# A change to a kernel

A Trainium2 kernel in Tile for eight cores. Each change is traced through the code before it is run; then its result is given, and at the end why.

## The inputs

From the reference program:

~~~python
kernel_name = 'mk_prb_d1_jaxref_r8_33caee'
~~~

The reference program's inputs, by name, type and shape, before any split over the cores:

~~~text
L0_attn_x: bfloat16 [1, 2048, 128]
L0_attn_Wq: bfloat16 [128, 128]
L0_attn_bq: bfloat16 [128]
L0_attn_Wk: bfloat16 [128, 128]
L0_attn_bk: bfloat16 [128]
L0_attn_Wv: bfloat16 [128, 128]
L0_attn_bv: bfloat16 [128]
L0_attn_Wo: bfloat16 [128, 128]
L0_attn_bo: bfloat16 [128]
L0_attn_U: bfloat16 [8, 8]
L0_attn_V: bfloat16 [8, 8]
L0_ffn_Wqkv: bfloat16 [6, 128, 3072]
L0_ffn_q_scale: bfloat16 [6, 64]
L0_ffn_k_scale: bfloat16 [6, 64]
L0_ffn_Wo: bfloat16 [6, 1024, 128]
L0_ffn_ln_g: bfloat16 [6, 128]
L0_ffn_ln_b: bfloat16 [6, 128]
L0_ffn_W1: bfloat16 [6, 128, 682]
L0_ffn_b1: bfloat16 [6, 682]
L0_ffn_W2: bfloat16 [6, 341, 128]
L0_ffn_b2: bfloat16 [6, 128]
~~~

## The kernel

This version passes the check below.

~~~python
import numpy as np
import ml_dtypes
from concourse import mybir
import concourse.bass as bass
F32 = mybir.dt.float32
BF = mybir.dt.bfloat16
I32 = mybir.dt.int32
AF = mybir.ActivationFunctionType
ALU = mybir.AluOpType
AX = mybir.AxisListType
PSUM = bass.MemoryType.PSUM
GRP = [list(range(8))]
NEG = -1.0e30
NL = 6
QK0_ORDER = "bbbbbb"
QK_ORDER = "habbaahahabbbabbaahbbhaaaaaaaa"
ATT_ORDER = "bbabababaaa"
N_QK = "EEMEEMEEMEEM"
N_ATT = "MEMEMEMEMEMEMEMEMEMEMM"
N_FFN = "EE"
N_FFN2 = "MM"
_SH = ("core_a", "core_b", "hbm")
def input_shard_spec():
    return {
        "L0_attn_Wq": (_SH, None),
        "L0_attn_bq": (_SH,),
        "L0_attn_Wk": (_SH, None),
        "L0_attn_bk": (_SH,),
        "L0_attn_Wv": (_SH, None),
    }
class _Pack:
    def __init__(self):
        self.n = 0
        self.parts = []
        self.loc = {}
    def add(self, name, arr):
        arr = np.asarray(arr, np.float32)
        full = np.zeros((128, arr.shape[1]), np.float32)
        full[: arr.shape[0]] = arr
        self.loc[name] = (self.n, arr.shape[1])
        self.parts.append(full)
        self.n += arr.shape[1]
    def array(self):
        return np.concatenate(self.parts, 1)
def _consts():
    b = _Pack()
    p = np.arange(128)
    b.add("ident", np.eye(128))
    q = p % 32
    kk = np.arange(64)
    ok = (kk[None] >= q[:, None]) & (kk[None] <= q[:, None] + 32)
    b.add("maskS", np.where(ok, 0.0, NEG))
    b.add("cmat", np.eye(128) - 1.0 / 128)
    b.add("ones", np.ones((128, 2)) / 128.0)
    b.add("bones", np.stack([p < 64, p >= 64], 1))
    R = np.zeros((8, 128))
    R[p % 8, p] = 1
    b.add("R", R)
    b.add("bmask", (p[:, None] // 8) == (np.arange(128)[None] // 8))
    bm2 = np.zeros((16, 4, 3, 8))
    for g in range(4):
        if g % 2 == 0:
            bm2[g * 4:g * 4 + 8, g] = 1
    b.add("bm2", bm2.reshape(16, -1))
    f = _Pack()
    half = np.arange(0, 64, 2.0)
    inv = 1.0 / 10000.0 ** (half / 64)
    base = (half + 25.6) / 89.6
    base = np.concatenate([base, base])
    inv = np.concatenate([inv, inv])
    sgn = np.where(np.arange(64) < 32, -1.0, 1.0)
    tb = np.zeros((128, 3, 4, 64))
    for t in range(3):
        pos = (p + 128 * t) if t < 2 else (p % 32 - 32)
        ang = pos[:, None] * inv[None]
        sc = base[None] ** (pos[:, None] / 16.0)
        tb[:, t, 0] = np.cos(ang) * sc * 8.0
        tb[:, t, 1] = np.cos(ang) / sc
        tb[:, t, 2] = sgn * np.sin(ang) * sc * 8.0
        tb[:, t, 3] = sgn * np.sin(ang) / sc
    f.add("tb", tb.reshape(128, -1))
    r = p % 32
    nm = np.zeros((128, 4))
    nm[:, 0] = np.where((r >= 17) & (r < 25), -1.0, 0.0)
    nm[:, 1] = np.where((r >= 9) & (r < 17), -1.0, 0.0)
    nm[:, 2] = (r == 0)
    f.add("nm", nm)
    cores = []
    for c in range(8):
        k = _Pack()
        okc = ok.copy()
        if c == 0:
            okc[:32, :32] = False
        k.add("maskS0", np.where(okc, 0.0, NEG))
        sx = np.zeros((128, 8, 128))
        if c > 0:
            sx[:, c - 1] = np.eye(128)
        k.add("selx", sx.reshape(128, -1))
        k.add("flag", np.full((128, 2), float(c > 0)))
        cores.append(k.array())
    return b, f, k.loc, np.stack(cores)
def kernel(tc, ins, outs):
    nc = tc.nc
    V, S, G, T = nc.vector, nc.scalar, nc.gpsimd, nc.tensor
    x = ins["L0_attn_x"][0]
    out = outs[0][0]
    bp, fp, kloc, karr = _consts()
    bt = nc.inline_tensor(bp.array().astype(ml_dtypes.bfloat16), name="cst_b")
    ft = nc.inline_tensor(fp.array().astype(np.float32), name="cst_f")
    idt = nc.inline_tensor(np.eye(128).astype(np.float32), name="cst_i")
    kt = nc.inline_tensor(karr.astype(ml_dtypes.bfloat16), name="cst_k")
    pid = nc.partition_id()
    prv = (pid + 7) % 8
    from contextlib import ExitStack
    with ExitStack() as es:
        cp = es.enter_context(tc.tile_pool(name="cst", bufs=1))
        wp = es.enter_context(tc.tile_pool(name="wts", bufs=1))
        sp = es.enter_context(tc.tile_pool(name="work", bufs=2))
        sp1 = es.enter_context(tc.tile_pool(name="work1", bufs=1))
        ap_ = es.enter_context(tc.tile_pool(name="awork", bufs=2))
        pb = es.enter_context(tc.tile_pool(name="psb", bufs=4, space=PSUM))
        pa = es.enter_context(tc.tile_pool(name="psa", bufs=1, space=PSUM))
        def bank(nm):
            return pb.tile([128, 512], F32, name=nm, tag="b")
        def bankb(nm):
            return pb.tile([128, 1024], BF, name=nm, tag="b")
        cb = cp.tile([128, bp.n], BF, name="cb")
        cf = cp.tile([128, fp.n], F32, name="cf")
        ck = cp.tile([128, karr.shape[2]], BF, name="ck")
        xo = cp.tile([128, 2, 128], BF, name="xo")
        xh = cp.tile([64, 128], BF, name="xh")
        idf = cp.tile([128, 128], F32, name="idf")
        nc.sync.dma_start(out=xo[:], in_=x[bass.ds(pid * 256, 256), :].rearrange("(t p) c -> p t c", p=128))
        nc.sync.dma_start(out=xh[:], in_=x[bass.ds(prv * 256 + 192, 64), :])
        nc.scalar.dma_start(out=idf[:], in_=idt[:, :])
        nc.scalar.dma_start(out=cb[:], in_=bt[:, :])
        def C(n, rows=128):
            o, w = bp.loc[n]
            return cb[0:rows, o:o + w]
        def CF(n, rows=128):
            o, w = fp.loc[n]
            return cf[0:rows, o:o + w]
        def CK(n):
            o, w = kloc[n]
            return ck[:, o:o + w]
        ident, identf = C("ident"), idf[:]
        Wqkv = [wp.tile([128, 3072], BF, name=f"wqkv{l}", tag="wqkv", bufs=2) for l in range(NL)]
        Wo = [wp.tile([128, 8, 128], BF, name=f"wo{l}") for l in range(NL)]
        W1 = [wp.tile([128, 682], BF, name=f"w1{l}") for l in range(NL)]
        W2 = [wp.tile([128, 3, 128], BF, name=f"w2{l}") for l in range(NL)]
        cols = wp.tile([128, 12, NL], BF, name="cols")
        sct = wp.tile([128, NL, 2, 64], BF, name="sct")
        nc.gpsimd.memset(cols[:], 0.0)
        SZ = [128, 128, 85]
        def load_w(l):
            if l == 0:
                for c in (0, 1, 2):
                    nc.sync.dma_start(out=Wqkv[l][:, c * 1024:c * 1024 + 1024], in_=ins["L0_ffn_Wqkv"][l, :, c * 1024:c * 1024 + 1024])
            else:
                nc.sync.dma_start(out=Wqkv[l][:], in_=ins["L0_ffn_Wqkv"][l])
        def load_r(l):
            nc.sync.dma_start(out=Wo[l][:], in_=ins["L0_ffn_Wo"][l].rearrange("(c p) o -> p c o", p=128))
            nc.sync.dma_start(out=W1[l][:], in_=ins["L0_ffn_W1"][l])
            nc.sync.dma_start(out=W2[l][:, 0:2, :], in_=ins["L0_ffn_W2"][l, 0:256, :].rearrange("(c p) o -> p c o", p=128))
            nc.sync.dma_start(out=W2[l][0:85, 2, :], in_=ins["L0_ffn_W2"][l, 256:341, :])
        def load_small():
            for j, n in ((0, "q"), (1, "k")):
                src = ins[f"L0_ffn_{n}_scale"][:, :].unsqueeze(0)
                nc.sync.dma_start(out=sct[:, :, j, :], in_=src.to_broadcast([128, NL, 64]))
        def load_cols():
            for i in range(2):
                for c in range(3):
                    o = 341 * i + 128 * c
                    nc.gpsimd.dma_start(out=cols[0:SZ[c], 3 * i + c, :], in_=ins["L0_ffn_b1"][:, o:o + SZ[c]].rearrange("l p -> p l"))
            for i, n in enumerate(("ln_g", "ln_b", "b2")):
                nc.gpsimd.dma_start(out=cols[:, 6 + i, :], in_=ins["L0_ffn_" + n].rearrange("l p -> p l"))
        wq = wp.tile([16, 3, 128], BF, name="wq")
        bqk = wp.tile([16, 2], BF, name="bqk")
        uv = wp.tile([8, 2, 8], BF, name="uv")
        wof = wp.tile([128, 128], BF, name="wof")
        bcol = wp.tile([128, 2], BF, name="bcol")
        xa = wp.tile([128, 16, 128], BF, name="xa")
        def load_a():
            for i, n in enumerate(("Wq", "Wk", "Wv")):
                nc.gpsimd.dma_start(out=wq[:, i, :], in_=ins["L0_attn_" + n][:, :])
            nc.gpsimd.dma_start(out=bqk[:, 0:1], in_=ins["L0_attn_bq"][:].unsqueeze(1))
            nc.gpsimd.dma_start(out=bqk[:, 1:2], in_=ins["L0_attn_bk"][:].unsqueeze(1))
            nc.gpsimd.dma_start(out=uv[:, 0, :], in_=ins["L0_attn_U"][:, :])
            nc.gpsimd.dma_start(out=uv[:, 1, :], in_=ins["L0_attn_V"][:, :])
        def load_a2():
            nc.gpsimd.dma_start(out=wof[:], in_=ins["L0_attn_Wo"][:, :])
            nc.gpsimd.dma_start(out=bcol[:, 0:1], in_=ins["L0_attn_bv"][:].unsqueeze(1))
            nc.gpsimd.dma_start(out=bcol[:, 1:2], in_=ins["L0_attn_bo"][:].unsqueeze(1))
        load_w(0)
        nc.sync.dma_start(out=cf[:], in_=ft[:, :])
        nc.sync.dma_start(out=ck[:], in_=kt[bass.ds(pid, 1)].rearrange("o p f -> (o p) f"))
        load_small()
        nc.sync.dma_start(out=xa[:], in_=x.rearrange("(t p) c -> p t c", p=128))
        load_a()
        load_r(0)
        load_cols()
        load_w(1)
        load_a2()
        for l in range(1, NL):
            load_r(l)
        for l in range(2, NL):
            load_w(l)
        def rsqrt(dst, s, np_, n, nm, iters=2, tg=""):
            y = sp.tile([128, n], F32, name=f"rsy{nm}", tag=f"rsy{n}{tg}")
            t = sp.tile([128, n], F32, name=f"rst{nm}", tag=f"rst{n}{tg}")
            V.tensor_scalar(y[0:np_].bitcast(I32), s.bitcast(I32), -0.5, float(0x5F3759DF), op0=ALU.mult, op1=ALU.add)
            for i in range(iters):
                V.scalar_tensor_tensor(t[0:np_], y[0:np_], -0.5, y[0:np_], op0=ALU.mult, op1=ALU.mult)
                V.tensor_tensor(t[0:np_], t[0:np_], s, op=ALU.mult)
                V.scalar_tensor_tensor(dst if i == iters - 1 else y[0:np_], t[0:np_], 1.5, y[0:np_], op0=ALU.add, op1=ALU.mult)
        def ln_tok(src, np_, n, dst, nm):
            mv = sp.tile([128, n, 2], F32, name=f"mv{nm}", tag=f"mv{nm}")
            st = sp.tile([128, n, 6], F32, name=f"st{nm}", tag=f"st{nm}")
            for i in range(n):
                V.bn_stats(st[0:np_, i, :], src[0:np_, i, :])
                V.bn_aggr(mv[0:np_, i, :], st[0:np_, i, :])
            ve = sp.tile([128, n], F32, name=f"ve{nm}", tag=f"ve{nm}")
            rs = sp.tile([128, n], F32, name=f"rr{nm}", tag=f"rr{nm}")
            V.tensor_scalar(ve[0:np_], mv[0:np_, :, 1], 1e-5, None, op0=ALU.add)
            rsqrt(rs[0:np_], ve[0:np_], np_, n, nm, 2, nm)
            for i in range(n):
                V.tensor_scalar(dst[0:np_, i, :], src[0:np_, i, :], mv[0:np_, i, 0:1], rs[0:np_, i:i + 1], op0=ALU.subtract, op1=ALU.mult)
        xno = cp.tile([128, 2, 128], F32, name="xno")
        ln_tok(xo, 128, 2, xno, "o")
        xhv = xh[:].unsqueeze(1)
        xnh = cp.tile([64, 1, 128], F32, name="xnh")
        ln_tok(xhv, 64, 1, xnh, "h")
        xT = sp.tile([128, 256], F32, name="xT0", tag="xT")
        p0 = bank("p0")
        for t in range(2):
            T.transpose(p0[:, t * 128:t * 128 + 128], xno[:, t, :], identf)
        T.transpose(p0[:, 256:320], xnh[:, 0, :], idf[0:64, 0:64])
        V.tensor_copy(xT[:], p0[:, 0:256])
        flag = cp.tile([128, 1], F32, name="flagf")
        V.tensor_copy(flag[:], CK("flag")[:, 0:1])
        hx0 = sp.tile([128, 34], F32, name="hx0")
        V.tensor_scalar(hx0[:, 0:33], p0[:, 256 + 31:256 + 64], flag[:], None, op0=ALU.mult)
        colf = cp.tile([128, 12, NL], F32, name="colf")
        b1f = cp.tile([128, 6, NL], F32, name="b1f")
        tabs = []
        for l in range(NL):
            tb = wp.tile([128, 3, 4, 64], BF, name=f"tb{l}")
            E = V if l == 0 else G
            tbc = CF("tb").rearrange("p (t j c) -> p t j c", t=3, j=4)
            E.tensor_tensor(tb[:, :, 0:2, :], tbc[:, :, 0:2, :], sct[:, l].unsqueeze(1).to_broadcast([128, 3, 2, 64]), op=ALU.mult)
            for i in range(2):
                E.tensor_tensor(tb[:, :, 2:4, 32 * i:32 * i + 32], tbc[:, :, 2:4, 32 * i:32 * i + 32],
                                sct[:, l, :, 32 - 32 * i:64 - 32 * i].unsqueeze(1).to_broadcast([128, 3, 2, 32]), op=ALU.mult)
            tabs.append(tb)
        def prep_b1():
            V.tensor_copy(colf[:], cols[:])
            V.tensor_copy(b1f[:], colf[:, 0:6, :])
            b1p = bank("b1p")
            for l in range(NL):
                for i in range(6):
                    off = 341 * (i // 3) + 128 * (i % 3)
                    n = SZ[i % 3]
                    T.matmul(b1p[0:n, l * 6 + i:l * 6 + i + 1], W1[l][:, off:off + n], cols[:, 7, l:l + 1], start=True, stop=True)
            for i in range(6):
                n = SZ[i % 3]
                pv_ = b1p[0:n, 0:36].rearrange("p (l i) -> p l i", l=NL)[:, :, i]
                V.tensor_tensor(b1f[0:n, i, :], pv_, colf[0:n, i, :], op=ALU.add)
        def exchange(mine, n, nm):
            return exchange_b(exchange_a(mine, n, nm), n, nm)
        def exchange_a(mine, n, nm):
            ev = sp.tile([128, 8, n], BF, name=f"ev{nm}", tag=f"ev{n}")
            with tc.collective(replica_groups=GRP, shared_outs=[ev[:]], sems=1) as cc:
                (recv,) = cc.sems
                cc.remote_dma_broadcast_einops(ev[:], mine[:], remote_sem=recv, repeat="R p f -> S p R f")
                cc.wait_inc(recv, 16, acquire=[ev[:]])
            return ev
        def exchange_b(ev, n, nm):
            hx = bank(f"hx{nm}")
            sx = CK("selx").rearrange("p (r c) -> p r c", r=8)
            for r in range(8):
                gate[nm[0]] = T.matmul(hx[:, 0:n], sx[:, r, :], ev[:, r, :], start=(r == 0), stop=(r == 7)).ins
            return hx
        def abank(nm):
            return pa.tile([128, 512], F32, name=nm, tag="ax", bufs=3)
        def amax(nm):
            return pa.tile([128, 512], F32, name=nm, tag="ax", bufs=3)
        wu = sp1.tile([128, 128], BF, name="wu")
        bvf = sp1.tile([128, 2], F32, name="bvf")
        YN = wp.tile([128, 16, 16], BF, name="YN")
        xhi = wp.tile([128, 2048], BF, name="xhi")
        ZQ = [wp.tile([128, 2, 512], BF, name=f"ZQ{g}") for g in range(4)]
        ZK = wp.tile([128, 2048], BF, name="ZK")
        zv = wp.tile([128, 16, 2, 128], BF, name="zv")
        BU = sp1.tile([128, 16, 8], BF, name="BU")
        BV = sp1.tile([128, 16, 8], BF, name="BV")
        def a_setup():
            pr = abank("prep")
            T.matmul(pr[:, 0:16], C("R", 8), uv[:].rearrange("p a b -> p (a b)"), start=True, stop=True)
            rep = sp1.tile([128, 2, 8], BF, name="rep")
            V.tensor_copy(rep[:], pr[:, 0:16].rearrange("p (a b) -> p a b", a=2))
            bm = C("bmask").rearrange("p (h r) -> p h r", h=16)
            V.tensor_tensor(BU[:], bm, rep[:, 0, :].unsqueeze(1).to_broadcast([128, 16, 8]), op=ALU.mult)
            V.tensor_tensor(BV[:], bm, rep[:, 1, :].unsqueeze(1).to_broadcast([128, 16, 8]), op=ALU.mult)
            BV2 = sp1.tile([16, 4, 32], BF, name="BV2")
            V.memset(BV2[:], 0.0)
            V.tensor_tensor(BV2[:, :, 1:25].rearrange("p g (i r) -> p g i r", i=3),
                            C("bm2", 16).rearrange("p (g i r) -> p g i r", g=4, i=3),
                            rep[0:16, 1, :].unsqueeze(1).unsqueeze(1).to_broadcast([16, 4, 3, 8]), op=ALU.mult)
            BV2f = BV2[:].rearrange("p g r -> p (g r)")
            yield
            pr2 = abank("prep2")
            T.matmul(pr2[:, 0:128], wq[:, 0, :], BV2f, start=True, stop=True)
            T.matmul(pr2[:, 128:256], wq[:, 1, :], BV2f, start=True, stop=True)
            T.matmul(pr2[:, 256:272], wq[:, 2, :], BV[0:16, 0:2, :].rearrange("p h r -> p (h r)"), start=True, stop=True)
            T.matmul(pr2[:, 280:281], BV2f, bqk[:, 0:1], start=True, stop=True)
            T.matmul(pr2[:, 281:282], BV2f, bqk[:, 1:2], start=True, stop=True)
            wz = sp1.tile([128, 2, 272], BF, name="wz")
            V.tensor_copy(wz[:, 0, :], pr2[:, 0:272])
            V.tensor_tensor(wz[:, 1, :], pr2[:, 0:272], wz[:, 0, :], op=ALU.subtract)
            zb = sp1.tile([128, 2], F32, name="zb")
            sq8 = float(1.0 / np.sqrt(np.float32(8.0)))
            V.tensor_scalar(zb[:, 0:1], pr2[:, 280:281], sq8, None, op0=ALU.mult)
            V.tensor_tensor(zb[:, 1:2], pr2[:, 281:282], CF("nm")[:, 2:3], op=ALU.add)
            yield
            G.memset(zv[:], 0.0)
            G.memset(zv[:, :, 0, 8:9], 1.0)
            G.memset(zv[:, :, 1, 40:41], 1.0)
            for g in range(4):
                G.memset(ZQ[g][0:64, 1, :], 0.0)
                G.memset(ZQ[g][64:128, 0, :], 0.0)
            for g in range(4):
                gs = slice(g * 512, g * 512 + 512)
                xng = ap_.tile([128, 4, 128], F32, name=f"xng{g}", tag="xng", bufs=1)
                ln_tok(xa[:, 4 * g:4 * g + 4, :], 128, 4, xng, f"a")
                yield
                yield
                px = amax("px")[:]
                for i in range(4):
                    T.transpose(px[:, i * 128:i * 128 + 128], xng[:, i, :], identf)
                xlo = ap_.tile([128, 512], BF, name=f"xlo{g}", tag="xlo", bufs=1)
                S.copy(xhi[:, gs], px)
                V.tensor_tensor(xlo[:], px, xhi[:, gs], op=ALU.subtract)
                yield
                for qk in range(2):
                    pz = abank("pz")[:]
                    wsl = slice(qk * 128, qk * 128 + 128)
                    T.matmul(pz, wz[:, 0, wsl], xhi[:, gs], start=True, stop=False)
                    T.matmul(pz, wz[:, 1, wsl], xhi[:, gs], start=False, stop=False)
                    T.matmul(pz, wz[:, 0, wsl], xlo[:], start=False, stop=True)
                    zf = ap_.tile([128, 512], F32, name=f"zf{qk}{g}", tag="zf", bufs=1)
                    S.activation(zf[:], pz, AF.Identity, bias=zb[:, qk:qk + 1], scale=(sq8 if qk == 0 else 1.0))
                    zh = ap_.tile([128, 512], BF, name=f"zh{qk}{g}", tag="zh", bufs=1)
                    S.activation(zh[:], pz, AF.Identity, bias=zb[:, qk:qk + 1], scale=(sq8 if qk == 0 else 1.0))
                    if qk == 0:
                        for h in range(2):
                            r = slice(64 * h, 64 * h + 64)
                            V.scalar_tensor_tensor(ZQ[g][r, h, :], zh[r, :], CF("nm")[r, qk:qk + 1], zf[r, :], op0=ALU.mult, op1=ALU.add)
                    else:
                        V.scalar_tensor_tensor(ZK[:, gs], zh[:], CF("nm")[:, qk:qk + 1], zf[:], op0=ALU.mult, op1=ALU.add)
                yield
            pvz = abank("pvz")
            for t in range(16):
                T.matmul(pvz[:, t * 16:t * 16 + 16], xhi[:, t * 128:t * 128 + 128], wz[:, 0, 256:272], start=True, stop=True)
            for h in range(2):
                V.tensor_copy(zv[:, :, h, 32 * h:32 * h + 8], pvz[:, 0:256].rearrange("p (t h r) -> p t h r", t=16, h=2)[:, :, h])
            yield
        def a_oproj():
            pw1 = abank("pw1")
            pwt = pw1[:].bitcast(BF)
            T.transpose(pwt[:, 0:128], wof[:], ident)
            woT = sp1.tile([128, 128], BF, name="woT")
            V.tensor_copy(woT[:], pwt[:, 0:128])
            yield
            pw2 = abank("pw2")
            T.matmul(pw2[:, 0:128], BU[:].rearrange("p h r -> p (h r)"), woT[:], start=True, stop=True)
            T.matmul(pw2[:, 128:129], BV[:].rearrange("p h r -> p (h r)"), bcol[:, 0:1], start=True, stop=True)
            V.tensor_copy(wu[:], pw2[:, 0:128])
            V.tensor_copy(bvf[:, 0:1], pw2[:, 128:129])
            V.tensor_copy(bvf[:, 1:2], bcol[:, 1:2])
            yield
        nmbs = {}
        def a_pass1(qc):
            mp = ap_.tile([128, 2, 4, 4], F32, name=f"mp{qc}", tag="mp")
            for qt in range(4):
                for kc in range(4):
                    for h in range(2):
                        ps = amax("ps")
                        T.matmul(ps[:], ZQ[qc][:, h, qt * 128:qt * 128 + 128], ZK[:, kc * 512:kc * 512 + 512], start=True, stop=True)
                        V.tensor_reduce(mp[:, h, qt, kc:kc + 1], ps[:], axis=AX.X, op=ALU.max)
                        yield
            nm_ = ap_.tile([128, 2, 4], F32, name=f"nm{qc}", tag="nm")
            V.tensor_reduce(nm_[:], mp[:], axis=AX.X, op=ALU.max, negate=True)
            nmb = ap_.tile([128, 8], BF, name=f"nmb{qc}", tag="nmb")
            V.tensor_copy(nmb[:], nm_[:].rearrange("p h q -> p (h q)"))
            nmbs[qc] = nmb
        def a_pass2(qc):
            nmb = nmbs[qc]
            pm = abank("pm")
            for h in range(2):
                for qt in range(4):
                    T.matmul(pm[64 * h:64 * h + 1, qt * 128:qt * 128 + 128], nmb[:, h * 4 + qt:h * 4 + qt + 1], ident, start=True, stop=True)
            for h in range(2):
                V.tensor_copy(ZQ[qc][64 * h:64 * h + 1, h, :], pm[64 * h:64 * h + 1, :])
            yield
            yield
            pv_ = pa.tile([128, 512], F32, name="pv", tag="av", bufs=1)
            prev = []
            def flush():
                kc, h, PA = prev.pop(0)
                T.matmul(pv_[:], zv[:, kc, h, :], PA[:], start=(kc == 0 and h == 0), stop=(kc == 15 and h == 1), skip_group_check=True)
            for kc in range(16):
                for h in range(2):
                    if len(prev) == 2:
                        flush()
                    pe = abank("pe")
                    T.matmul(pe[:], ZK[:, kc * 128:kc * 128 + 128], ZQ[qc][:, h, :], start=True, stop=True)
                    PA = ap_.tile([128, 512], BF, name=f"PA{qc}{kc}{h}", tag="PA", bufs=4)
                    S.activation(PA[:], pe[:], AF.Exp)
                    prev.append((kc, h, PA))
                    yield
            flush()
            yield
            flush()
            ys = ap_.tile([64, 512], F32, name=f"ys{qc}", tag="ys")
            V.tensor_copy(ys[:], pv_[0:64, :])
            yield
            pyt = abank("pyt")
            for qt in range(4):
                T.transpose(pyt[:, qt * 64:qt * 64 + 64], ys[:, qt * 128:qt * 128 + 128], idf[0:64, 0:64])
            pv4 = pyt[:, 0:256].rearrange("p (q h r) -> p q h r", q=4, h=2)
            rdy = ap_.tile([128, 4, 2], F32, name=f"rdy{qc}", tag="rdy")
            V.reciprocal(rdy[:], pv4[:, :, :, 8])
            V.tensor_tensor(YN[:, qc * 4:qc * 4 + 4, :].rearrange("p q (h r) -> p q h r", h=2), pv4[:, :, :, 0:8],
                            rdy[:].unsqueeze(3).to_broadcast([128, 4, 2, 8]), op=ALU.mult)
        done = {"s": 0, "M": 0}
        def s_all():
            yield from a_setup()
            done["s"] = 1
        def m_all():
            for qc in range(4):
                yield from a_pass1(qc)
                done["M"] = qc + 1
        def e_all():
            for qc in range(4):
                while done["M"] <= qc:
                    next(gens["M"], None)
                yield from a_pass2(qc)
                if qc == 1:
                    yield from a_oproj()
        gens = {"s": s_all(), "M": m_all(), "E": e_all()}
        epos = [0]
        seg = []
        def pull(kind, n=1):
            with tc.high_priority(-2500):
                for _ in range(n):
                    kd = kind
                    if not done["s"]:
                        kd = "s"
                    elif kd == "E" and done["M"] <= epos[0] // 36:
                        kd = "M"
                    if kd == "E":
                        epos[0] += 1
                    ins_ = nc.cur_bb.bb.instructions
                    n0 = len(ins_)
                    next(gens[kd], None)
                    seg.extend(i.name for i in ins_[n0:] if i.engine == mybir.EngineType.PE)
        def close_segment(inst):
            for nm in seg:
                tc.add_manual_dep(inst, nm, mybir.DependencyInfo(mybir.DependencyClass.NoSync, mybir.DependencyReason.DATA), reason="segment end")
            seg.clear()
        gate = {}
        for l in range(NL):
            if l > 0:
                pay = sp.tile([128, 34], BF, name=f"pay{l}", tag="pay")
                V.tensor_copy(pay[:], xT[:, 222:256])
                eva = exchange_a(pay, 34, f"a{l}")
            xs = sp.tile([128, 288], BF, name=f"xs{l}", tag="xs")
            V.tensor_copy(xs[0:64, 160:288], xT[0:64, 128:256])
            S.copy(xs[64:128, 160:288], xT[64:128, 127:255])
            V.tensor_copy(xs[0:64, 32:160], xT[0:64, 0:128])
            S.copy(xs[64:128, 33:160], xT[64:128, 0:127])
            W = Wqkv[l]
            kT = sp.tile([128, 8, 288], BF, name=f"kT{l}", tag="kT", bufs=1)
            qT = sp.tile([128, 8, 256], BF, name=f"qT{l}", tag="qT", bufs=1)
            xn2 = sp.tile([128, 256], F32, name=f"x2{l}", tag="xT")
            VW = [sp.tile([128, 4, 512], BF, name=f"vw{l}{t}", tag=f"vw{t}") for t in range(2)]
            tb = tabs[l]
            Wv = W[:, 2048:3072].rearrange("p (j a c) -> p j a c", j=8, a=2)
            def vwin(t, w):
                pvw = bank("pvw")
                for par in range(2):
                    T.matmul(pvw[64 * par:64 * par + 64, :], xs[:, t * 128 + 32 * w:t * 128 + 32 * w + 64], Wv[:, :, par, :], start=True, stop=True)
                S.copy(VW[t][:, w, :], pvw[:])
            def halo():
                if l == 0:
                    hx = hx0
                else:
                    hx = exchange_b(eva, 34, f"a{l}")[:, 1:34]
                V.tensor_copy(xs[0:64, 0:32], hx[0:64, 1:33])
                S.copy(xs[64:128, 0:33], hx[64:128, 0:33])
                yield
                ph = bank("ph")
                for c in range(8):
                    T.matmul(ph[:, c * 32:c * 32 + 32], W[:, 1024 + c * 128:1024 + c * 128 + 128], xs[:, 0:32], start=True, stop=True)
                sqh = sp.tile([128, 8, 32], BF, name=f"sqh{l}", tag="sqh")
                S.activation(sqh[:], ph[:, 0:256].rearrange("p (c k) -> p c k", c=8), AF.Square)
                yield
                ssh = bank("ssh")
                for c in range(8):
                    g, j = c // 2, c % 2
                    T.matmul(ssh[32 * g:32 * g + 32, 2 * j:2 * j + 2], sqh[:, c, :], C("bones"), start=True, stop=True)
                kvh = bank("kvh")
                for g in range(4):
                    T.matmul(kvh[32 * g:32 * g + 32, 0:256], xs[:, 0:32], W[:, 1024 + g * 256:1024 + g * 256 + 256], start=True, stop=True)
                ssv = sp.tile([128, 4], F32, name=f"ssv{l}", tag="ssv4")
                V.tensor_scalar(ssv[:], ssh[:, 0:4], 1e-24, None, op0=ALU.max)
                rsh = sp.tile([128, 4], F32, name=f"rsh{l}", tag="rsh")
                rsqrt(rsh[:], ssv[:], 128, 4, f"h{l}")
                khn = sp.tile([128, 4, 64], BF, name=f"khn{l}", tag="khn")
                V.tensor_tensor(khn[:], kvh[:, 0:256].rearrange("p (h c) -> p h c", h=4), rsh[:].unsqueeze(2).to_broadcast([128, 4, 64]), op=ALU.mult)
                yield
                vwin(0, 0)
                khc = sp.tile([128, 4, 64], BF, name=f"khc{l}", tag="khc")
                khs = sp.tile([128, 4, 64], BF, name=f"khs{l}", tag="khs")
                V.tensor_tensor(khc[:], khn[:], tb[:, 2, 1, :].unsqueeze(1).to_broadcast([128, 4, 64]), op=ALU.mult)
                for i in range(2):
                    V.tensor_tensor(khs[:, :, 32 * i:32 * i + 32], khn[:, :, 32 - 32 * i:64 - 32 * i],
                                    tb[:, 2, 3, 32 * i:32 * i + 32].unsqueeze(1).to_broadcast([128, 4, 32]), op=ALU.mult)
                yield
                kth = bank("kth")
                for j in range(2):
                    T.matmul(kth[:, j * 128:j * 128 + 128], khc[:, 2 * j:2 * j + 2, :], ident, start=True, stop=False)
                    T.matmul(kth[:, j * 128:j * 128 + 128], khs[:, 2 * j:2 * j + 2, :], ident, start=False, stop=True)
                S.copy(kT[:, :, 0:32].rearrange("p (g j) k -> p j g k", j=2), kth[:, 0:256].rearrange("p (j g k) -> p j g k", j=2, g=4))
            def qk(t):
                xt = xs[:, 32 + t * 128:160 + t * 128]
                sq = sp.tile([128, 16, 128], BF, name=f"sq{l}{t}", tag="sq")
                for b4 in range(4):
                    pr = bank("pr")
                    for i in range(4):
                        c = b4 * 4 + i
                        T.matmul(pr[:, i * 128:i * 128 + 128], W[:, c * 128:c * 128 + 128], xt, start=True, stop=True)
                    S.activation(sq[:, b4 * 4:b4 * 4 + 4, :], pr[:].rearrange("p (c k) -> p c k", c=4), AF.Square)
                    yield
                ss = bank("ss")
                for c in range(16):
                    T.matmul(ss[:, 2 * c:2 * c + 2], sq[:, c, :], C("bones"), start=True, stop=True)
                ssv = sp.tile([128, 32], F32, name=f"sv{l}{t}", tag="ssv32")
                V.tensor_scalar(ssv[:], ss[:, 0:32], 1e-24, None, op0=ALU.max)
                rs = sp.tile([128, 32], F32, name=f"rs{l}{t}", tag="rs32")
                rsqrt(rs[:], ssv[:], 128, 32, f"{l}{t}")
                yield
                vwin(t, 3)
                vwin(t, 2)
                yield
                qn = sp.tile([128, 32, 64], BF, name=f"qn{l}{t}", tag="qn")
                qc = sp.tile([128, 32, 64], BF, name=f"qc{l}{t}", tag="qc")
                qs = sp.tile([128, 32, 64], BF, name=f"qs{l}{t}", tag="qs")
                for b4 in range(4):
                    pq = bank("pq")
                    T.matmul(pq[:], xt, W[:, b4 * 512:b4 * 512 + 512], start=True, stop=True)
                    V.tensor_tensor(qn[:, b4 * 8:b4 * 8 + 8, :], pq[:].rearrange("p (h c) -> p h c", h=8),
                                    rs[:, b4 * 8:b4 * 8 + 8].unsqueeze(2).to_broadcast([128, 8, 64]), op=ALU.mult)
                    if b4 % 2 == 1:
                        j = b4 // 2
                        hs = slice(16 * j, 16 * j + 16)
                        V.tensor_tensor(qc[:, hs, :], qn[:, hs, :], tb[:, t, j, :].unsqueeze(1).to_broadcast([128, 16, 64]), op=ALU.mult)
                        for i in range(2):
                            V.tensor_tensor(qs[:, hs, 32 * i:32 * i + 32], qn[:, hs, 32 - 32 * i:64 - 32 * i],
                                            tb[:, t, 2 + j, 32 * i:32 * i + 32].unsqueeze(1).to_broadcast([128, 16, 32]), op=ALU.mult)
                    yield
                vwin(t, 1)
                if t == 1:
                    vwin(t, 0)
                yield
                for b4 in range(4):
                    pt = bank("pt")
                    for i in range(4):
                        c = b4 * 4 + i
                        T.matmul(pt[:, i * 128:i * 128 + 128], qc[:, 2 * c:2 * c + 2, :], ident, start=True, stop=False)
                        T.matmul(pt[:, i * 128:i * 128 + 128], qs[:, 2 * c:2 * c + 2, :], ident, start=False, stop=True)
                    src = pt[:].rearrange("p (c k) -> p c k", c=4)
                    if b4 < 2:
                        S.copy(qT[:, b4 * 4:b4 * 4 + 4, t * 128:t * 128 + 128], src)
                    else:
                        S.copy(kT[:, b4 * 4 - 8:b4 * 4 - 4, 32 + t * 128:160 + t * 128], src)
                    yield
            OT = sp.tile([128, 8, 256], BF, name=f"OT{l}", tag="OT", bufs=1)
            def att(t):
                Sp = [bank("S0"), bank("S1")]
                mS = CK("maskS0") if t == 0 else C("maskS")
                for par in range(2):
                    T.matmul(Sp[par][:], ident, mS.unsqueeze(1).to_broadcast([128, 8, 64]), start=True, stop=False, skip_group_check=True)
                for j in range(8):
                    for w in range(4):
                        for par in range(2):
                            r = slice(par * 64, par * 64 + 64)
                            a0 = t * 128 + 32 * w
                            gate["s"] = T.matmul(Sp[par][32 * w:32 * w + 32, j * 64:j * 64 + 64], qT[r, j, a0:a0 + 32], kT[r, j, a0:a0 + 64],
                                     start=False, stop=False, skip_group_check=True).ins
                ng = sp.tile([128, 2, 8], BF, name=f"ng{l}{t}", tag="ng")
                for par in range(2):
                    V.tensor_reduce(ng[:, par, :], Sp[par][:].rearrange("p (j k) -> p j k", j=8), axis=AX.X, op=ALU.max, negate=True)
                yield
                P = sp.tile([128, 8, 2, 64], BF, name=f"P{l}{t}", tag="P")
                for par in range(2):
                    T.matmul(Sp[par][:], ident, ng[:, par, :].unsqueeze(2).to_broadcast([128, 8, 64]), start=False, stop=True, skip_group_check=True)
                    S.activation(P[:, :, par, :], Sp[par][:].rearrange("p (j k) -> p j k", j=8), AF.Exp)
                yield
                sm = sp.tile([128, 2, 8], F32, name=f"sm{l}{t}", tag="sm")
                rD = sp.tile([128, 2, 8], BF, name=f"rD{l}{t}", tag="rD")
                Pn = sp.tile([128, 8, 2, 64], BF, name=f"Pn{l}{t}", tag="Pn")
                for par in range(2):
                    V.tensor_reduce(sm[:, par, :], P[:, :, par, :], axis=AX.X, op=ALU.add)
                with nc.allow_low_precision(reason="softmax weights are bf16"):
                    V.reciprocal(rD[:], sm[:])
                for g in range(2):
                    V.tensor_tensor(Pn[:, 4 * g:4 * g + 4], P[:, 4 * g:4 * g + 4],
                                    rD[:, :, 4 * g:4 * g + 4].rearrange("p a j -> p j a").unsqueeze(3).to_broadcast([128, 4, 2, 64]), op=ALU.mult)
                yield
                PT = sp.tile([128, 8, 128], BF, name=f"PT{l}{t}", tag="PT")
                pp = bankb("pp")
                for g in range(2):
                    for j in range(4 * g, 4 * g + 4):
                        T.transpose(pp[:, j * 128:j * 128 + 128], Pn[:, j].rearrange("p a k -> p (a k)"), ident)
                    S.copy(PT[:, 4 * g:4 * g + 4, :], pp[:, g * 512:g * 512 + 512].rearrange("p (j q) -> p j q", j=4))
                yield
                for g in range(2):
                    po = bank("po")
                    for j in range(4 * g, 4 * g + 4):
                        for w in range(4):
                            for par in range(2):
                                r = slice(par * 64, par * 64 + 64)
                                T.matmul(po[r, (j - 4 * g) * 128 + w * 32:(j - 4 * g) * 128 + w * 32 + 32], VW[t][r, w, j * 64:j * 64 + 64],
                                         PT[r, j, w * 32:w * 32 + 32], start=True, stop=True)
                    if g == 0:
                        S.copy(OT[:, 0:4, t * 128:t * 128 + 128], po[:].rearrange("p (c k) -> p c k", c=4))
                    else:
                        V.tensor_copy(OT[:, 4:8, t * 128:t * 128 + 128], po[:].rearrange("p (c k) -> p c k", c=4))
                yield
                py = bank("py")
                for c in range(8):
                    mi = T.matmul(py[:, 0:128], Wo[l][:, c, :], OT[:, c, t * 128:t * 128 + 128], start=(c == 0), stop=(c == 7))
                gate["v"] = V.tensor_tensor(xn2[:, t * 128:t * 128 + 128], py[:, 0:128], xT[:, t * 128:t * 128 + 128], op=ALU.add).ins
                yield
            def run(order, g, last=True):
                for ch in order:
                    next(g[ch], None)
                if last:
                    for it in g.values():
                        for _ in it:
                            pass
            def pulls(p):
                for k in p:
                    pull(k)
            gq = dict(a=qk(0), b=qk(1), h=halo())
            if l == 0:
                pull("s", 3)
                run(QK0_ORDER, gq, False)
                pull("s", 30)
                run(QK_ORDER, gq)
            else:
                run(QK0_ORDER, gq, False)
                next(gq["h"])
                with tc.issue_after(gate["a"]):
                    pulls(N_QK)
                    run(QK_ORDER[1:], gq)
            ga = dict(a=att(0), b=att(1))
            run("b", ga, False)
            with tc.issue_after(gate["s"]):
                pulls(N_ATT)
            run(ATT_ORDER, ga)
            if l == 0:
                with tc.issue_after(gate["v"]):
                    prep_b1()
            xT = xn2
            xn3 = sp.tile([128, 256], F32, name=f"x3{l}", tag="xT")
            def ffn():
                pay2 = sp.tile([128, 2], BF, name=f"payb{l}", tag="payb")
                V.tensor_copy(pay2[:], xT[:, 254:256])
                evb = exchange_a(pay2, 2, f"b{l}")
                xf = sp.tile([128, 256], BF, name=f"xf{l}", tag="xf")
                V.tensor_copy(xf[0:64, :], xT[0:64, :])
                V.tensor_copy(xf[64:128, 1:256], xT[64:128, 0:255])
                yield
                hx2 = exchange_b(evb, 2, f"b{l}")
                V.tensor_copy(xf[64:128, 0:1], hx2[64:128, 1:2])
                pdd = bank("pdd")
                T.matmul(pdd[:, 0:256], C("cmat"), xf[:], start=True, stop=True)
                ds = sp.tile([128, 256], BF, name=f"ds{l}", tag="ds")
                S.copy(ds[:], pdd[:, 0:256])
                dq = sp.tile([128, 256], BF, name=f"dq{l}", tag="dq")
                S.activation(dq[:], pdd[:, 0:256], AF.Square)
                yield
                pvr = bank("pvr")
                for t in range(2):
                    T.matmul(pvr[:, t:t + 1], dq[:, t * 128:t * 128 + 128], C("ones")[:, 0:1], start=True, stop=True)
                vv = sp.tile([128, 2], F32, name=f"vv{l}", tag="vv")
                V.tensor_scalar(vv[:], pvr[:, 0:2], 1e-5, None, op0=ALU.add)
                rr = sp.tile([128, 2], F32, name=f"rrf{l}", tag="rrf")
                rsqrt(rr[:], vv[:], 128, 2, f"f{l}")
                yield
                prb = bank("prb")
                for t in range(2):
                    mi = T.matmul(prb[:, t * 128:t * 128 + 128], rr[:, t:t + 1].to_broadcast([128, 128]), identf, start=True, stop=True).ins
                xnf = sp.tile([128, 256], BF, name=f"xnf{l}", tag="xnf")
                V.scalar_tensor_tensor(xnf[:], ds[:], colf[:, 6, l:l + 1], prb[:, 0:256], op0=ALU.mult, op1=ALU.mult)
                yield
                us = []
                pz = []
                for i in range(3):
                    n = SZ[i]
                    pz_ = bank("pz")
                    T.matmul(pz_[0:n, 0:256], W1[l][:, 341 + 128 * i:341 + 128 * i + n], xnf[:], start=True, stop=True)
                    T.matmul(pz_[0:n, 256:512], W1[l][:, 128 * i:128 * i + n], xnf[:], start=True, stop=True)
                    ge = sp.tile([128, 256], BF, name=f"ge{l}{i}", tag=f"ge{i}")
                    S.activation(ge[0:n, :], pz_[0:n, 0:256], AF.Gelu, bias=b1f[0:n, 3 + i, l:l + 1])
                    u = sp.tile([128, 256], BF, name=f"u{l}{i}", tag=f"u{i}")
                    V.scalar_tensor_tensor(u[0:n, :], pz_[0:n, 256:512], b1f[0:n, i, l:l + 1], ge[0:n, :], op0=ALU.add, op1=ALU.mult)
                    us.append(u)
                yield
                pw = bank("pw")
                for i in range(3):
                    n = SZ[i]
                    mi = T.matmul(pw[:, 0:256], W2[l][0:n, i, :], us[i][0:n, :], start=(i == 0), stop=(i == 2))
                V.scalar_tensor_tensor(xn3[:], pw[:, 0:256], colf[:, 8, l:l + 1], xT[:], op0=ALU.add, op1=ALU.add)
                yield
            gf = ffn()
            next(gf)
            next(gf)
            with tc.issue_after(gate["b"]):
                pulls(N_FFN)
                next(gf)
                next(gf)
                pulls(N_FFN2)
            for _ in gf:
                pass
            xT = xn3
        for _ in gens["M"]:
            pass
        for _ in gens["E"]:
            pass
        YR = wp.tile([128, 8, 32], BF, name="YR")
        from concourse.kernels.custom_comms.mesh import tile_mesh_alltoall_device
        tile_mesh_alltoall_device(tc, YR[:], YN[:].rearrange("p (s t) c -> p s (t c)", s=8), replica_groups=GRP)
        yT = sp1.tile([128, 256], BF, name="yT")
        for t in range(2):
            yc = sp1.tile([128, 8, 16], BF, name=f"yc{t}")
            V.tensor_copy(yc[:], YR[:, :, t * 16:t * 16 + 16])
            pyb = bankb("pyb")
            T.transpose(pyb[:, 0:128], yc[:].rearrange("p r c -> p (r c)"), ident)
            S.activation(yT[:, t * 128:t * 128 + 128], pyb[:, 0:128], AF.Identity, bias=bvf[:, 0:1])
        pf = bank("pf")
        T.matmul(pf[:, 0:256], wu[:], yT[:], start=True, stop=True)
        fin = sp1.tile([128, 256], F32, name="fin")
        V.scalar_tensor_tensor(fin[:], pf[:, 0:256], bvf[:, 1:2], xT[:], op0=ALU.add, op1=ALU.add)
        pt2 = bank("pt2")
        for t in range(2):
            T.transpose(pt2[:, t * 128:t * 128 + 128], fin[:, t * 128:t * 128 + 128], identf)
        fo = sp1.tile([128, 256], BF, name="fo")
        V.tensor_tensor(fo[:], pt2[:, 0:256], xo[:].rearrange("p t c -> p (t c)"), op=ALU.add)
        ev = sp1.tile([128, 8, 256], BF, name="evf")
        with tc.collective(replica_groups=GRP, shared_outs=[ev[:]], sems=1) as cc:
            (recv,) = cc.sems
            cc.remote_dma_broadcast_einops(ev[:], fo[:], remote_sem=recv, repeat="R p f -> S p R f")
            cc.wait_inc(recv, 16, acquire=[ev[:]])
        nc.sync.dma_start(out=out[:, :].rearrange("(r t p) c -> p r t c", r=8, t=2), in_=ev[:].rearrange("p r (t c) -> p r t c", t=2))
~~~

## The check

Each version is built for the chip and then run in the instruction-level simulator with its race detector on. The run must end, and the outputs must be finite and agree with the reference within bounds. A version can fail by a data race, a semaphore race, a deadlock, NaN or inf, wrong values, a read of memory that it has not written, or a refusal by the build. The simulator fills memory that was never written with NaN and refuses most reads of bytes that still belong to an earlier tile. Tile gives a tile its slot at its first write; tiles of one tag take their slots in the order in which the code first writes them, while other ready work may be reordered; a deadlock over slots is found when the kernel is built.

## Change 1, to the kernel above

~~~diff
--- before.py
+++ after.py
@@ -13,7 +13,7 @@
 NEG = -1.0e30
 NL = 6
 QK0_ORDER = "bbbbbb"
-QK_ORDER = "habbaahahabbbabbaahbbhaaaaaaaa"
+QK_ORDER = "hbabahbabahbabbahabbbaaaaaaaa"
 ATT_ORDER = "bbabababaaa"
 N_QK = "EEMEEMEEMEEM"
 N_ATT = "MEMEMEMEMEMEMEMEMEMEMM"
@@ -400,7 +400,7 @@
                 for qt in range(4):
                     T.matmul(pm[64 * h:64 * h + 1, qt * 128:qt * 128 + 128], nmb[:, h * 4 + qt:h * 4 + qt + 1], ident, start=True, stop=True)
             for h in range(2):
-                V.tensor_copy(ZQ[qc][64 * h:64 * h + 1, h, :], pm[64 * h:64 * h + 1, :])
+                S.copy(ZQ[qc][64 * h:64 * h + 1, h, :], pm[64 * h:64 * h + 1, :])
             yield
             yield
             pv_ = pa.tile([128, 512], F32, name="pv", tag="av", bufs=1)
@@ -422,7 +422,7 @@
             yield
             flush()
             ys = ap_.tile([64, 512], F32, name=f"ys{qc}", tag="ys")
-            V.tensor_copy(ys[:], pv_[0:64, :])
+            S.copy(ys[:], pv_[0:64, :])
             yield
             pyt = abank("pyt")
             for qt in range(4):
@@ -496,7 +496,7 @@
                     hx = hx0
                 else:
                     hx = exchange_b(eva, 34, f"a{l}")[:, 1:34]
-                V.tensor_copy(xs[0:64, 0:32], hx[0:64, 1:33])
+                S.copy(xs[0:64, 0:32], hx[0:64, 1:33])
                 S.copy(xs[64:128, 0:33], hx[64:128, 0:33])
                 yield
                 ph = bank("ph")
@@ -607,36 +607,36 @@
                     T.matmul(Sp[par][:], ident, ng[:, par, :].unsqueeze(2).to_broadcast([128, 8, 64]), start=False, stop=True, skip_group_check=True)
                     S.activation(P[:, :, par, :], Sp[par][:].rearrange("p (j k) -> p j k", j=8), AF.Exp)
                 yield
-                sm = sp.tile([128, 2, 8], F32, name=f"sm{l}{t}", tag="sm")
-                rD = sp.tile([128, 2, 8], BF, name=f"rD{l}{t}", tag="rD")
-                Pn = sp.tile([128, 8, 2, 64], BF, name=f"Pn{l}{t}", tag="Pn")
-                for par in range(2):
-                    V.tensor_reduce(sm[:, par, :], P[:, :, par, :], axis=AX.X, op=ALU.add)
-                with nc.allow_low_precision(reason="softmax weights are bf16"):
-                    V.reciprocal(rD[:], sm[:])
-                for g in range(2):
-                    V.tensor_tensor(Pn[:, 4 * g:4 * g + 4], P[:, 4 * g:4 * g + 4],
-                                    rD[:, :, 4 * g:4 * g + 4].rearrange("p a j -> p j a").unsqueeze(3).to_broadcast([128, 4, 2, 64]), op=ALU.mult)
-                yield
                 PT = sp.tile([128, 8, 128], BF, name=f"PT{l}{t}", tag="PT")
                 pp = bankb("pp")
                 for g in range(2):
                     for j in range(4 * g, 4 * g + 4):
-                        T.transpose(pp[:, j * 128:j * 128 + 128], Pn[:, j].rearrange("p a k -> p (a k)"), ident)
+                        T.transpose(pp[:, j * 128:j * 128 + 128], P[:, j].rearrange("p a k -> p (a k)"), ident)
                     S.copy(PT[:, 4 * g:4 * g + 4, :], pp[:, g * 512:g * 512 + 512].rearrange("p (j q) -> p j q", j=4))
                 yield
+                On = sp.tile([128, 16, 64], BF, name=f"On{l}{t}", tag="On")
+                rD = sp.tile([128, 16], F32, name=f"rD{l}{t}", tag="rD")
+                pd = bank("pd")
+                po = [bank("po0"), bank("po1")]
                 for g in range(2):
-                    po = bank("po")
+                    for j in range(4 * g, 4 * g + 4):
+                        T.matmul(pd[:, 2 * j:2 * j + 2], PT[:, j, :], C("bones"), start=True, stop=True)
+                    V.reciprocal(rD[:, 8 * g:8 * g + 8], pd[:, 8 * g:8 * g + 8])
                     for j in range(4 * g, 4 * g + 4):
                         for w in range(4):
                             for par in range(2):
                                 r = slice(par * 64, par * 64 + 64)
-                                T.matmul(po[r, (j - 4 * g) * 128 + w * 32:(j - 4 * g) * 128 + w * 32 + 32], VW[t][r, w, j * 64:j * 64 + 64],
-                                         PT[r, j, w * 32:w * 32 + 32], start=True, stop=True)
-                    if g == 0:
-                        S.copy(OT[:, 0:4, t * 128:t * 128 + 128], po[:].rearrange("p (c k) -> p c k", c=4))
-                    else:
-                        V.tensor_copy(OT[:, 4:8, t * 128:t * 128 + 128], po[:].rearrange("p (c k) -> p c k", c=4))
+                                h8 = 2 * (j - 4 * g) + par
+                                T.matmul(po[g][w * 32:w * 32 + 32, h8 * 64:h8 * 64 + 64], PT[r, j, w * 32:w * 32 + 32],
+                                         VW[t][r, w, j * 64:j * 64 + 64], start=True, stop=True)
+                    V.tensor_tensor(On[:, 8 * g:8 * g + 8, :], po[g][:].rearrange("p (h c) -> p h c", h=8),
+                                    rD[:, 8 * g:8 * g + 8].unsqueeze(2).to_broadcast([128, 8, 64]), op=ALU.mult)
+                yield
+                pot = bankb("pot")
+                for g in range(2):
+                    for c in range(4 * g, 4 * g + 4):
+                        T.transpose(pot[:, c * 128:c * 128 + 128], On[:, 2 * c:2 * c + 2, :].rearrange("p a c -> p (a c)"), ident)
+                    S.copy(OT[:, 4 * g:4 * g + 4, t * 128:t * 128 + 128], pot[:, g * 512:g * 512 + 512].rearrange("p (c q) -> p c q", c=4))
                 yield
                 py = bank("py")
                 for c in range(8):
~~~

### Trace

1. The diff, in order.
 - `QK_ORDER` changes the interleaving of `qk(0)`, `qk(1)` and `halo()`. It affects first-write order of tag `b` banks.
 - `a_pass2`: the `pm` row to `ZQ[qc]` copy moves from Vector to Scalar.
 - `a_pass2`: the `pv_` to `ys` copy moves to Scalar.
 - `halo`: `xs[0:64, 0:32]` moves to Scalar.
 - `att`: the `sm`, `rD`, `Pn` block is removed and `P` is transposed raw. New are `On`, an F32 `rD` [128,16], banks `pd`, `po0`, `po1`, `pot`, a product with operands exchanged, and a final transpose into `OT`.

2. Does the new `QK_ORDER` put a read before its write? In layers above 0, `next(gq["h"])` stands for character 0 and `QK_ORDER[1:]` follows; character 0 is still `h`. `qk(0)` reads `xs[:, 32:160]`, whose column 32 on partitions 64-127 comes from `S.copy(xs[64:128, 0:33], ...)` in halo's first step, which precedes the first `a`. The six opening `b` steps read columns 160-287 and, in `vwin(1,3)` and `vwin(1,2)`, columns 192-287. All are written by the layer head. `h` occurs at positions 0, 5, 10 and 16, four times, while halo has five pieces; the `kth` piece runs in the drain loop of `run`, still before `att`. Each step writes and consumes its own banks, so reordering whole steps leaves none held across them. This closes.

3. Are the three Scalar copies legal? Scalar reads PSUM and writes SBUF. `pm[64*h:64*h+1]` goes to the same partition of `ZQ`, starting at 0 or 64, with 512 elements. `ys` takes `pv_[0:64, :]`, fp32 to fp32, after the second `flush()`, which issues the last matmul into `pv_`. `xs[0:64, 0:32]` takes `hx[0:64, 1:33]`, 32 columns each; in layer 0 `hx0` has columns 0-32 written. Tile derives the semaphores from these accesses. Bytes and shapes are unchanged, so this closes.

4. Does the `att` step count still fit? Old yields: after `ng`, `P`, `Pn`, `PT`, `OT`, `xn2`, six in all. New: after `ng`, `P`, `PT`, `On`, `OT`, `xn2`, again six. `run("b")` plus `bbabababaaa` gives six each to a and b.

5. Can the banks of tag `b` lock up? The order is b1, b2, b3, a1, b4, a2. After a1, `S0` and `S1` of `att(0)` are live, which leaves two of four banks. b4 first writes `pd`, then `po0`, then `po1`. `pd` stays live until the second reciprocal. `po0` has its last reader in the g=0 `V.tensor_tensor(On[:, 0:8, :], ...)`, which is written ahead of the first `po1` matmul and needs only `po0`, `rD`. So `po0` comes free with no dependence on a2. `po1` then has a slot. No cycle appears.

6. Do the sums and indices agree? `PT[:, j, :]` is [128 (par,k), 128 q]; `C("bones")` is [128,2]. The product at `pd[:, 2j:2j+2]` is the sum per q and par. `rD` column 2j+par meets `On` row 8g + 2(j-4g) + par = 2j+par. For j=0 these are columns 0,1; for j=5, g=1, 10,11; for j=7, 14,15. All 16 columns of `pd` are written before their reciprocal. The exponent has the bf16 maximum subtracted, so each sum is near or above one, without inf. Normalising after the product gives the same quotient.

7. Is `OT` laid out as before? `On[:, 2c:2c+2, :]` flattens to 128 columns (par, c), and the transpose puts them on partitions 64*par + c, the old layout. `pot` is 1024 bf16, one 2 KiB bank. `V.tensor_tensor` takes one PSUM input, `po[g]`, and `rD` from SBUF. `On` replaces `Pn` at 2048 bytes a buffer, so space hardly moves.

8. Can Vector reading `pd` collide with the g=1 matmuls into `pd`? They are one tensor and one bank on two engines, and Tile serialises any such pair. The same holds for `pot` between `S.copy` and the second group of transposes. Closed.

9. Is the new product safe between TensorE's own writes? The lines are `r = slice(par * 64, par * 64 + 64)`, `T.matmul(po[g][w * 32:w * 32 + 32, h8 * 64:h8 * 64 + 64], PT[r, j, w * 32:w * 32 + 32], VW[t][r, w, ...])`. First trip, g=0, j=0, w=0:
 - par=0 contracts partitions 0-63, row tile 0, and writes `po0` partitions 0-31, columns 0-63.
 - par=1 contracts partitions 64-127, row tile 64, and writes `po0` partitions 0-31, columns 64-127.
 The two are adjacent in the queue, on disjoint halves of the array, with the same bank and the same quadrant. A middle trip, j=2, w=2, hits `po0` partitions 64-95, columns 256-319 and 320-383. The last, g=1, j=7, w=3, hits `po1` partitions 96-127, columns 384-447 and 448-511.

10. What orders that pair? Different operand rows let the matmuls run concurrently; the Trainium skill's TensorE page gives starts about 4 ns apart for distinct row groups. The skill's PSUM page states that different row tiles may not access one bank at the same time, that software must order them, and that two TensorE writes from different row tiles of one tiling mode into one bank and quadrant raise `PSUM_COLLISION`. Tile gives two TensorE instructions queue order only, which it names as insufficient across row tiles. No other engine's access stands between par=0 and par=1, so no wait is generated.

11. Did the removed form have this exposure? It wrote `po[r, ...]` with `r` at 64*par, so row tile 0 wrote quadrants 0-1 and row tile 64 wrote quadrants 2-3, disjoint quadrants. The score matmuls use `Sp[par]`, one bank per row tile. `vwin`, `pd` and `pot` contract all 128 rows, so their row tiles overlap. The new `po[g]` alone combines two disjoint row tiles in one quadrant.

12. Weighing: steps 2 to 8 close on the code. Steps 9 and 10 leave an unordered pair of PSUM writes, repeated for each j and w in every `att` of all six layers, on any schedule. The values would be right arithmetically and no lockup is visible. The expected first failure is a PSUM bank conflict reported as a race at the first `po0` pair. The remaining doubt is whether the check models conflicts within TensorE.

Verdict before the run: it fails with a data race (chance of passing: 14 in 100).

### Result

The version failed with a data race.

~~~text
concourse.bass_interp.WorkerRaceCondition: Worker process crashed during simulation: 1 (exit code 1), 2 (exit code 1), 3 (exit code 1), 4 (exit code 1), 5 (exit code 1), 6 (exit code 1), 7 (exit code 1), 8 (exit code 1)
Worker 1 raised bass_rust.PsumBankConflict: PSUM bank conflict (core 0): PE WRITE(po0_1129) and the earlier PE WRITE(po0_1129) both use PSUM bank 0, partitions 0-31, and nothing orders them: the earlier instruction is PE instruction #677 and engine PE is only synchronized with PE instructions through #563. PSUM collision: two Tensor Engine matmuls from different row tiles (stationary operands at SBUF partitions 0 and 64, tiling mode 64x32) write the same PSUM bank quadrant (partitions 0-31 and 0-31) without ordering. The PE array runs different row tiles of one tiling mode concurrently; on trn [cut]
Prior Instruction I-1136 :  PE Matmult wait:S[Activation_88]>=37 out=[dt.float32@po0_1129_set:[[512, 32], [1, 64]]] in=[dt.bfloat16@vw01_317_set:[[2048, 64], [1, 64]], dt.bfloat16@PT01_1043_set:[[1024, 64], [1, 32]]] start_tensor_calc=True stop_tensor_calc=True tile_size=(64, 32) tile_position=(0, 0) ldweights=False  layer=timed_kernel
Current Instruction I-1137 :  PE Matmult out=[dt.float32@po0_1129_set+64:[[512, 32], [1, 64]]] in=[dt.bfloat16@vw01_317_set+131072:[[2048, 64], [1, 64]], dt.bfloat16@PT01_1043_set+65536:[[1024, 64], [1, 32]]] start_tensor_calc=True stop_tensor_calc=True tile_size=(64, 32) tile_position=(64, 0) ldweights=False  layer=timed_kernel
Prior Instruction Traceback:
File "kernel.py", line 672, in kernel
run(ATT_ORDER, ga)
File "kernel.py", line 648, in run
next(g[ch], None)
File "kernel.py", line 630, in att
T.matmul(po[g][w * 32:w * 32 + 32, h8 * 64:h8 * 64 + 64], PT[r, j, w * 32:w * 32 + 32],
Current Instru
~~~

## Trying a fix

Steps 9 to 11 found this. I-1136 at `tile_position=(0, 0)` and I-1137 at `(64, 0)` are the par=0 and par=1 products, both in `po0_1129`, bank 0, partitions 0-31; the message is cut. Each row tile needs its own bank, so `po` must be indexed by `par`.

~~~diff
--- before.py
+++ after.py
@@ -619,17 +619,17 @@
                 pd = bank("pd")
                 po = [bank("po0"), bank("po1")]
-                for g in range(2):
-                    for j in range(4 * g, 4 * g + 4):
-                        T.matmul(pd[:, 2 * j:2 * j + 2], PT[:, j, :], C("bones"), start=True, stop=True)
-                    V.reciprocal(rD[:, 8 * g:8 * g + 8], pd[:, 8 * g:8 * g + 8])
-                    for j in range(4 * g, 4 * g + 4):
-                        for w in range(4):
-                            for par in range(2):
-                                r = slice(par * 64, par * 64 + 64)
-                                h8 = 2 * (j - 4 * g) + par
-                                T.matmul(po[g][w * 32:w * 32 + 32, h8 * 64:h8 * 64 + 64], PT[r, j, w * 32:w * 32 + 32],
-                                         VW[t][r, w, j * 64:j * 64 + 64], start=True, stop=True)
-                    V.tensor_tensor(On[:, 8 * g:8 * g + 8, :], po[g][:].rearrange("p (h c) -> p h c", h=8),
-                                    rD[:, 8 * g:8 * g + 8].unsqueeze(2).to_broadcast([128, 8, 64]), op=ALU.mult)
+                for j in range(8):
+                    T.matmul(pd[:, 2 * j:2 * j + 2], PT[:, j, :], C("bones"), start=True, stop=True)
+                V.reciprocal(rD[:], pd[:, 0:16])
+                for j in range(8):
+                    for w in range(4):
+                        for par in range(2):
+                            r = slice(par * 64, par * 64 + 64)
+                            T.matmul(po[par][w * 32:w * 32 + 32, j * 64:j * 64 + 64], PT[r, j, w * 32:w * 32 + 32],
+                                     VW[t][r, w, j * 64:j * 64 + 64], start=True, stop=True)
+                for par in range(2):
+                    V.tensor_tensor(On[:].rearrange("p (j a) c -> p j a c", j=8, a=2)[:, :, par, :],
+                                    po[par][:].rearrange("p (j c) -> p j c", j=8),
+                                    rD[:].rearrange("p (j a) -> p j a", j=8, a=2)[:, :, par].unsqueeze(2).to_broadcast([128, 8, 64]), op=ALU.mult)
                 yield
                 pot = bankb("pot")
~~~

Each `po[par]` now takes writes from one row tile only, 8 blocks of 64 columns, exactly 512. The new risk is that `po0` and `po1` live together beside the other block's `S0` and `S1`, four banks in all. Finishing all of `pd` and its single reciprocal first frees the slot for `po1` without waiting on a later step. Column 2j+par of `rD` still meets row 2j+par of `On`. A fault hidden in a later layer remains possible. Chance of passing: 87 in 100.

The patched version passed the check.

The run confirms that the patched version builds, ends and agrees with the reference; it was not run on a chip. The patch cures the fault. "so `po` must be indexed by `par`" is too strong: separate quadrants per row tile, as in the removed `po[r, ...]`, also satisfy the rule. The code shows no other place to mend.

## Why change 1 failed

The deciding rule is in the Trainium skill's PSUM page: different row tiles of one tiling mode may not write one bank and quadrant at the same time, and software has to order them. Tile adds nothing beyond queue order between two TensorE accesses to one tile when no other engine's access stands between them. Before the change, `po[r, ...]` protected these lines, because the output quadrants followed the contracted rows.

A chip would be expected to report it too: the same page gives error 1004 for such pairs at four or more fp32 columns per matmul, and these write 64.

The trace in hindsight. Steps 9 and 10 decided it, and both hold. Step 11 holds as well. The order in step 5, b1, b2, b3, a1, b4, a2, recounts as stated from `"b"` and `bbabababaaa`. The first result settles the doubt left in step 12: the check does model TensorE against itself. The patched version's pass bears out the bank count with `po0` and `po1` live together.

To carry over. When a change exchanges matmul operands so that the output partitions no longer follow the contracted rows, list the row tile, the tiling mode and the PSUM bank quadrant of each matmul, and check that no two different row tiles of one tiling mode write one quadrant of a bank without a wait or an explicit drain between them.
